# A change to a kernel

A Trainium2 kernel in raw Bass. Each change is traced through the code before it is run; then its result is given, and at the end why.

## The inputs

From the reference program:

~~~python
kernel_name = 'mk_xattn_ffn_d2_seqx_r8_1077e9'
~~~

The reference program's inputs, by name, type and shape:

~~~text
x: float32 [4, 256, 256]
ctx_2048: float32 [4, 1601, 256]
pos_BxS2: int32 [4, 1601]
itok_BxS_4096_4607: int32 [4, 256]
itok_BxS_0_1023: int32 [4, 256]
L0_xattn_Wq: float32 [2048, 256]
L0_xattn_Wk: float32 [512, 256]
L0_xattn_Wv: float32 [512, 256]
L0_xattn_Wo: float32 [256, 2048]
L0_xattn_q_norm_w: float32 [128]
L0_xattn_k_norm_w: float32 [128]
L0_ffn_gate_w: float32 [256, 32]
L0_ffn_w_gate: float32 [32, 256, 176]
L0_ffn_w_up: float32 [32, 256, 176]
L0_ffn_w_down: float32 [32, 176, 256]
L0_ffn_sw_gate: float32 [256, 352]
L0_ffn_sw_up: float32 [256, 352]
L0_ffn_sw_down: float32 [352, 256]
L1_xattn_W_kvc: float32 [256, 64]
L1_xattn_W_dq: float32 [256, 96]
L1_xattn_W_uq: float32 [96, 2048]
L1_xattn_W_qr: float32 [96, 1024]
L1_xattn_W_uk: float32 [64, 2048]
L1_xattn_W_kr: float32 [64, 64]
L1_xattn_W_uv: float32 [64, 2048]
L1_xattn_W_o: float32 [2048, 256]
L1_ffn_gate_w: float32 [256, 768]
L1_ffn_up_w: float32 [256, 768]
L1_ffn_down_w: float32 [768, 256]
L1_ffn_gate_scale: float32 [768]
L1_ffn_up_scale: float32 [768]
L1_ffn_down_scale: float32 [256]
~~~

## The kernel

This version passes the check below. Parts that the changes do not touch are left out, as marked.

~~~python
import concourse.bass as bass
from concourse import mybir
from contextlib import ExitStack
import numpy as np
F32 = mybir.dt.float32
# ... lines 6 to 11 stand in the diff
P = 128
B, S, D = 4, 256, 256
TOK = B * S
TT = TOK // P
CTX = 1601
DC = D // P
KVH, REP, HD = 4, 4, 128
# ... lines 19 to 25 left out
ROUND = 1.5 * 2 ** 23
# ... lines 27 to 33 left out
LOOKBACK = 8
WIN = LOOKBACK + 1
ROW = KVC + R1
CT = -(-CTX // P)
TAB_ROWS = LOOKBACK + CTX + LOOKBACK
BQ = P // H1
BLOCKS = TOK // BQ
BK = BQ * WIN
STEP_BLOCKS = 4
# ... lines 43 to 45 left out
NSTEP = BLOCKS // STEP_BLOCKS
FI = 768
FC = FI // P
E4M3_MAX = 448.0
QUANT_STEPS = 10
class Scope:
# ... lines 52 to 61 left out
    def sb(self, name, shape, dt=F32):
        return self.stack.enter_context(self.nc.sbuf_tensor(f"{self.name}_{name}", shape, dt))
    def ps(self, name, shape, dt=F32):
        return self.stack.enter_context(self.nc.psum_tensor(f"{self.name}_{name}", shape, dt))
    def sem(self, name):
        self.sems.append(self.nc.alloc_semaphore(name=f"{self.name}_{name}"))
        return self.sems[-1]
def wait(eng, sem, value):
    if not isinstance(value, int) or value > 0:
        eng.wait_ge(sem, value)
def prepare(nc, t, x):
    with Scope(nc, "prep") as sc:
# ... lines 74 to 76 left out
        ident = sc.sb("ident", [P, P])
# ... lines 78 to 94 left out
        rows = sc.sb("rows", [P, 2, CT, ROW])
        ones = sc.sb("ones", [P, 1])
# ... lines 97 to 99 left out
        ps = [sc.ps(f"k{i}", [P, 4, ROW]) for i in range(2)]
# ... lines 101 to 105 left out
        kv_in, kv_out, w_in, w_out, rows_out = ([sc.sem(f"{n}{i}") for i in range(2)] for n in ("kv_in", "kv_out", "w_in", "w_out", "rows_out"))
        WEIGHTS = [("wq_l", "wq_s", 4096), ("wkv_l", "wkv_s", 2048), ("wo_l", "wo_s", 4096)]
        with nc.Block() as block:
            @block.sync
            def _(sp):
# ... lines 111 to 124 left out
                for b in range(B):
# ... lines 126 to 136 left out
                    base, full = b * TAB_ROWS + LOOKBACK, (CT - 1) * P
# ... lines 138 to 201 left out
                def high(b):
                    for n in (2 * b, 2 * b + 1):
                        act.wait_ge(s["xT_done"], n + 1)
                        for c in range(DC):
                            wait(act, s[f"kv_lo{c}"], b - 1)
                        o = (n % 2) * P
                        nc.scalar.activation(kv32[:, b % 2, :, o:o + P], xT_ps[n % 2][:, :, :], ACT.Copy).then_inc(s["xT_used"], 1)
                    act.wait_ge(kv_in[b % 2], 16 * (b // 2 + 1))
                    act.wait_ge(s["xT_used"], 2 * b + 2)
                    wait(act, kv_out[b % 2], 16 * (b // 2))
                    for c in range(DC):
                        nc.scalar.activation(kvhl[:, b % 2, 0, c, :], kv32[:, b % 2, c, :], ACT.Copy).then_inc(s["kv_hi"], 1)
                def values(b):
                    wait(act, rows_out[b % 2], 32 * (b // 2))
                    for q in range(GROUPS_K):
                        m = min(4, CT - 4 * q)
                        act.wait_ge(s["k_done"], GROUPS_K * b + q + 1)
                        nc.scalar.activation(rows[:, b % 2, 4 * q:4 * q + m, 0:KVC], ps[(GROUPS_K * b + q) % 2][:, 0:m, 0:KVC],
                                             ACT.Copy).then_inc(s["k_values"], 1)
# ... lines 221 to 260 left out
                nc.gpsimd.tensor_tensor(mv[:, :, 1], mv[:, :, 1], nhalf[:, :], ALU.pow).then_inc(s["rstd_ready"], 1)
# ... lines 262 to 264 left out
                    nc.gpsimd.tensor_tensor(whl[i % 2][:, 1, :], w32[i % 2][:, :], whl[i % 2][:, 0, :], ALU.subtract).then_inc(s["w_lo"], 1)
# ... lines 266 to 285 left out
                def link(ins):
                    steps[0] += 1
                    ins.then_inc(s["angle"], 1)
                    dve.wait_ge(s["angle"], steps[0])
                def low(b):
                    dve.wait_ge(s["kv_hi"], DC * b + 1)
                    V.tensor_tensor(kvhl[:, b % 2, 1, 0, :], kv32[:, b % 2, 0, :], kvhl[:, b % 2, 0, 0, :], ALU.subtract).then_inc(s["kv_lo0"], 1)
# ... lines 293 to 343 left out
POOL_ORDER = [x for x in FIRST_GROUP if x[0] in ("KV", "Q")]
PER_GROUP = {"KV": PAIRS, "Q": 2, "KT": NB, "QT": 2, "AT": 2, "WO": 2}
ROPE_STEPS = 8
ROPE_STEPS_FIRST = 6
# ... lines 348 to 361 left out
def attend(nc, t, x, groups=GROUPS):
    with Scope(nc, "att") as sc:
# ... lines 364 to 366 left out
        wq = sc.sb("wq", [P, 2, 2, DC, REP * HD], BF16)
        wo = sc.sb("wo", [P, 2, 2, REP, D], BF16)
        kw, qw, ident = sc.sb("kw", [P, HD]), sc.sb("qw", [P, HD]), sc.sb("ident", [P, P])
# ... lines 370 to 382 left out
        V = sc.sb("V", [P, 2, KT, 2, HD], BF16)
# ... lines 384 to 403 left out
        load, wq_load, tab_load = ([sc.sem(f"{n}{i}") for i in range(2)] for n in ("load", "wq_load", "tab_load"))
        wo_load = [sc.sem(f"wo_load{i}") for i in range(2)]
        gathered, stored = ([sc.sem(f"{n}{i}") for i in range(2)] for n in ("gathered", "stored"))
# ... lines 407 to 425 left out
        with nc.Block() as block:
# ... lines 427 to 560 left out
                def tail(g):
                    bk, bn, _ = before.pop()
                    before.append((bk, bn, g - 1))
                    for i in range(3):
                        slot(i, g, 0, False, False, True)
# ... lines 566 to 694 left out
            def _(dve):
# ... lines 696 to 743 left out
                def slot(i, g, u, first, prep, last):
# ... lines 745 to 781 left out
            def _(pool):
# ... lines 783 to 806 left out
                def store(n):
                    pool.wait_ge(gathered[n % 2], 16 * (n // 2 + 1))
                    pool.dma_start(t["near_s"][n * P * WIN:(n + 1) * P * WIN, :].rearrange("(p j) c -> p (j c)", j=WIN), windows[:, n % 2, :]).then_inc(stored[n % 2], 16)
                pool.wait_ge(s["row_ready"], 2 + B)
                for n in range(TT):
                    wait(pool, stored[n % 2], 16 * (n // 2))
                    pool.indirect_dma_start(out=windows[:, n % 2, :], out_offset=None, in_=t["ktab_s"],
                                            in_offset=bass.IndirectOffsetOnAxis(ap=first_row[:, n:n + 1], axis=0)).then_inc(gathered[n % 2], 16)
# ... lines 815 to 817 left out
                for u in range(2):
                    pool.wait_ge(stored[u], 16 * (TT // 2))
# ... lines 820 to 837 stand in the diff
            def _(sp):
# ... lines 839 to 844 stand in the diff
                pool.wait_ge(s["half_set"], 1)
                pool.wait_ge(s["var_ready"], 1)
                nc.gpsimd.tensor_tensor(mv[:, :, 1], mv[:, :, 1], nhalf[:, :], ALU.pow).then_inc(s["rstd_ready"], 1)
            @block.tensor
            def _(pe):
                pe.wait_ge(s["ident_in"], 16)
                for n in range(TT):
                    pe.wait_ge(s["xn_ready"], n + 1)
                    wait(pe, s["t_lo"], n - 3)
                    for c in range(DC):
                        last = nc.tensor.transpose(ps[n % 4][:, c, :], xn[:, n, c * P:(c + 1) * P], ident[:, :])
                    last.then_inc(s["t_done"], 1)
            @block.scalar
            def _(act):
# ... lines 859 to 865 stand in the diff
                for n in range(TT):
                    nc.vector.bn_stats(stats[:, n, :], x[:, n, :]).then_inc(s["stat"], 1)
                for n in range(TT):
                    dve.wait_ge(s["stat"], n + 1)
                    nc.vector.bn_aggr(mv[:, n, :], stats[:, n, :]).then_inc(s["stat"], 1)
                dve.wait_ge(s["stat"], 2 * TT)
                nc.vector.tensor_scalar(mv[:, :, 1], mv[:, :, 1], LN_EPS, None, ALU.add).then_inc(s["var_ready"], 1)
# ... lines 873 to 887 stand in the diff
        gsel = sc.sb("gsel", [P, TT, GRP])
        few = sc.sb("few", [P, TT])
# ... lines 890 to 897 stand in the diff
            @block.tensor
            def _(pe):
                pe.wait_ge(s["gw_in"], 16)
# ... lines 901 to 904 left out
                pe.wait_ge(s["wide_in"], 64)
# ... lines 906 to 925 left out
            def _(dve):
                steps = [0]
                V = nc.vector
                def link(ins):
                    steps[0] += 1
                    ins.then_inc(s["step"], 1)
                    dve.wait_ge(s["step"], steps[0])
                def wide(ap, n):
                    return ap.to_broadcast([P, TT, n])
# ... lines 935 to 959 left out
                grouped = lambda a: a[:, :, :].rearrange("p t (g e) -> p t g e", g=GRP)
                link(V.tensor_tensor(grouped(logit), grouped(logit), spread, ALU.mult))
# ... lines 962 to 1119 stand in the diff
                        dve.wait_ge(s["quant"], done + k)
                    then(V.tensor_scalar(magic[:, :].bitcast(I32), w.bitcast(I32), 0x7F800000, None, ALU.bitwise_and), 1)
                    then(V.tensor_scalar(magic[:, :], magic[:, :], 2.0 ** -6, 1.5 * 2 ** 20, ALU.max, ALU.mult), 2)
                    then(V.tensor_tensor(y8[:, :], w, magic[:, :], ALU.add), 3)
                    then(V.tensor_tensor(y8[:, :], y8[:, :], magic[:, :], ALU.subtract), 4)
                    then(V.tensor_scalar(over[:, :], y8[:, :], E4M3_MAX, 3e38, ALU.is_gt, ALU.mult), 5)
                    then(V.tensor_scalar(magic[:, :], y8[:, :], -E4M3_MAX, 3e38, ALU.is_lt, ALU.mult), 6)
                    then(V.tensor_tensor(over[:, :], over[:, :], magic[:, :], ALU.add), 7)
# ... lines 1128 to 1146 stand in the diff
        DEPTH = 10
        wdq32, wdq = sc.sb("wdq32", [P, DC, QC]), sc.sb("wdq", [P, 2, DC, QC], BF16)
# ... lines 1149 to 1154 left out
        ident = sc.sb("ident", [P, P])
# ... lines 1156 to 1180 left out
        with nc.Block() as block:
            @block.sync
            def _(sp):
                for n in range(NSTEP):
                    wait(sp, s["o_done"], n - DEPTH + 1)
                    rows = t["near_s"][n * STEP_BLOCKS * BK:(n + 1) * STEP_BLOCKS * BK, :]
# ... lines 1187 to 1295 left out
                        wait(act, s["y_done"], tile - 1)
# ... lines 1297 to 1329 left out
            def _(dve):
# ... lines 1331 to 1333 left out
                V.tensor_tensor(wdq[:, 1, :, :], wdq32[:, :, :], wdq[:, 0, :, :], ALU.subtract).then_inc(s["w_lo"], 1)
# ... lines 1335 to 1341 left out
                def link(ins):
                    steps[0] += 1
                    ins.then_inc(s["mask"], 1)
                    dve.wait_ge(s["mask"], steps[0])
# ... lines 1346 to 1351 left out
                wide = [P, BLOCKS, WIN]
# ... lines 1353 to 1392 left out
                        dve.wait_ge(s["y_done"], tile + 1)
                        V.tensor_tensor(x[:, tile, :], b8[7][:, 0:D], x[:, tile, :], ALU.add).then_inc(s["added"], 1)
def feed_forward(nc, t, x, hhl, wq):
    with Scope(nc, "ffn") as sc:
        scales, dscale = sc.sb("scales", [P, 2, FC]), sc.sb("dscale", [P, D])
        silu, h = sc.sb("silu", [P, 2, SPAN]), sc.sb("h", [P, 2, SPAN])
        hs = sc.sb("hs", [P, 2, FC, TOK], BF16)
# ... lines 1400 to 1404 left out
        up_ps = [sc.ps(f"up{i}", [P, SPAN]) for i in range(4)]
        y_ps = [sc.ps(f"y{i}", [P, D]) for i in range(2)]
        with nc.Block() as block:
# ... lines 1408 to 1447 left out
            def _(dve):
                dve.wait_ge(s["in_"], 32)
                for f in range(STEPS):
                    for k in range(FC + 1):
# ... lines 1452 to 1458 left out
                        if k:
                            dve.wait_ge(s["h_hi"], q)
                            cols = slice(f * SPAN, (f + 1) * SPAN)
                            nc.vector.tensor_tensor(hs[:, 1, k - 1, cols], h[:, (q - 1) % 2, :], hs[:, 0, k - 1, cols], ALU.subtract).then_inc(s["h_lo"], 1)
                for n in range(TT):
                    dve.wait_ge(s["y_done"], n + 1)
                    wait(dve, s["added"], n - 1)
                    nc.vector.tensor_tensor(y[:, n % 2, :], y_ps[n % 2][:, :], dscale[:, :], ALU.mult).then_inc(s["scaled"], 1)
                    dve.wait_ge(s["scaled"], n + 1)
                    nc.vector.tensor_tensor(x[:, n, :], x[:, n, :], y[:, n % 2, :], ALU.add).then_inc(s["added"], 1)
def program(nc, t):
    def scratch(name, shape, dt):
        t[name] = nc.dram_tensor(name, shape, dt, kind="Internal").ap()
    scratch("kv_s", [B, P, 2 * DC * KP], BF16)
    scratch("tab_s", [B, P, 2 * KT * HALF], F32)
    scratch("wq_s", [KVH, P, 2, DC * REP * HD], BF16)
    scratch("wkv_s", [KVH, P, 2, DC * 2 * HD], BF16)
# ... lines 1476 to 1481 stand in the diff
        prepare(nc, t, x)
        attend(nc, t, x)
        with Scope(nc, "rest") as rest:
# ... lines 1485 to 1491 stand in the diff
    def rows(a, n):
        return np.ascontiguousarray(a.reshape(n, P, -1).transpose(1, 0, 2))
# ... lines 1494 to 1498 left out
    wq = np.asarray(i["L0_xattn_Wq"]).T.reshape(DC, P, KVH, REP * HD).transpose(1, 2, 0, 3)
# ... lines 1500 to 1502 left out
    gate, up, down = (np.asarray(i[f"L0_ffn_w_{n}"]) for n in ("gate", "up", "down"))
    sg, su = (np.asarray(i[f"L0_ffn_sw_{n}"]).reshape(D, 2, M).transpose(1, 0, 2) for n in ("gate", "up"))
    gate, up = np.concatenate([gate, sg]), np.concatenate([up, su])
    down = np.concatenate([down, np.asarray(i["L0_ffn_sw_down"]).reshape(2, M, D)])
# ... lines 1507 to 1518 left out
    wqr = np.asarray(i["L1_xattn_W_qr"]).reshape(QC, H1, R1)
    seg_ids = np.asarray(i["itok_BxS_0_1023"]).reshape(BLOCKS, BQ)
# ... lines 1521 to 1532 stand in the diff
        "pos_l": np.ascontiguousarray(pos.reshape(B * KT, P).T),
        "invf_l": np.broadcast_to((1.0 / 10000.0 ** (np.arange(0, HD, 2, dtype=np.float32) / HD)).astype(np.float32), (P, HALF)).copy(),
# ... lines 1535 to 1548 left out
        "segt_l": np.ascontiguousarray(seg_ids.reshape(TT, P).T.astype(np.int32)), "segq_l": seg_rows, "place_l": place, "own_l": own * np.float32(SCALE1), "own1_l": own,
        "f8_l": np.concatenate([chunks(i[f"L1_ffn_{n}_w"]).reshape(P, -1) for n in ("gate", "up", "down")], 1),
# ... lines 1551 to 1558 stand in the diff
def kernel(**inputs):
    import concourse.bacc as bacc
# ... lines 1561 to 1568 left out
~~~

## The check

Each version is built for the chip and then run in the instruction-level simulator with its race detector on. The run must end, and the outputs must be finite and agree with the reference within bounds. A version can fail by a data race, a semaphore race, a deadlock, NaN or inf, wrong values, a read of memory that it has not written, or a refusal by the build. The simulator fills memory that was never written with NaN and refuses most reads of bytes that still belong to an earlier tile.

## Change 1, to the kernel above

~~~diff
--- before.py
+++ after.py
@@ -6,6 +6,7 @@
 BF16 = mybir.dt.bfloat16
 I32 = mybir.dt.int32
 U32 = mybir.dt.uint32
+F16 = mybir.dt.float16
 ALU = mybir.AluOpType
 ACT = mybir.ActivationFunctionType
 AX = mybir.AxisListType
@@ -820,18 +821,30 @@
 E_ALL, TOPK, GRP, TOP_GRP = 32, 6, 4, 2
 M = 176
 EXPERTS = E_ALL + 2
-UP_ROWS = [(0, 64), (64, 64), (128, M - 128)]
-UP_COLS = [(0, 128), (128, 128), (256, 64 + M - 128)]
-UPW = UP_COLS[-1][0] + UP_COLS[-1][1]
+GU = 2 * M
+REST = M - P
+WA = DC * GU + D
+NSLOT = 80
+assert NSLOT >= (TOK * TOPK + E_ALL * (P - 1)) // P
+EMPTY = TOK
+FAR = 16384.0
+DOWN_HALF = 0.5 - 1.0 / 256
+SHARED = 2 * TT
+JOBS = SHARED + NSLOT
+WRING, XRING, YRING = 4, 6, 4
+CONST = {}
+for _name, _width in (("tri", P), ("before", E_ALL), ("upto", E_ALL), ("lane", P), ("slot", NSLOT), ("tokm", TT), ("zero", D)):
+    CONST[_name] = slice(sum(c.stop - c.start for c in CONST.values()), sum(c.stop - c.start for c in CONST.values()) + _width)
+NCONST = CONST["zero"].stop
+NCAST = CONST["upto"].stop
 SPAN = 512
 STEPS = TOK // SPAN
-assert NSTEP == EXPERTS - 2
-def normalize(nc, t, name, x, hhl, h32=None, loads=()):
+def normalize(nc, t, name, x, hhl, h32=None, loads=(), rows=None):
     with Scope(nc, name) as sc:
         xn = sc.sb("xn", [P, TT, D])
         stats, mv, nhalf, ident = sc.sb("stats", [P, TT, 6]), sc.sb("mv", [P, TT, 2]), sc.sb("nhalf", [P, TT]), sc.sb("ident", [P, P])
         ps = [sc.ps(f"t{i}", [P, DC, P]) for i in range(4)]
-        names = ["ident_in", "half_set", "stat", "var_ready", "rstd_ready", "xn_ready", "t_done", "t_hi", "t_lo"]
+        names = ["ident_in", "half_set", "stat", "var_ready", "rstd_ready", "xn_ready", "t_done", "t_hi", "t_lo", "rows_out"]
         s = {n: sc.sem(n) for n in names}
         with nc.Block() as block:
             @block.sync
@@ -839,6 +852,10 @@
                 sp.dma_start(ident[:, :], t["ident_l"]).then_inc(s["ident_in"], 16)
                 for dst, src, loaded in loads:
                     sp.dma_start(dst, src).then_inc(loaded, 16)
+                if rows is not None:
+                    sp.wait_ge(s["xn_ready"], TT)
+                    sp.dma_start(rows[0:TOK, :].rearrange("(n p) d -> p n d", p=P), xn[:, :, :]).then_inc(s["rows_out"], 16)
+                    sp.wait_ge(s["rows_out"], 16)
             @block.gpsimd
             def _(pool):
                 nc.gpsimd.memset(nhalf[:, :], -0.5).then_inc(s["half_set"], 1)
@@ -859,7 +876,8 @@
                 for n in range(TT):
                     act.wait_ge(s["t_done"], n + 1)
                     if h32 is not None:
-                        nc.scalar.activation(h32[:, :, n * P:(n + 1) * P], ps[n % 4][:, :, :], ACT.Copy)
+                        nc.scalar.activation(h32[:, :, n * P:(n + 1) * P], ps[n % 4][:, :, :], ACT.Copy).then_inc(s["t_lo"], 1)
+                        continue
                     nc.scalar.activation(hhl[:, 0, :, n * P:(n + 1) * P], ps[n % 4][:, :, :], ACT.Copy).then_inc(s["t_hi"], 1)
             @block.vector
             def _(dve):
@@ -873,15 +891,14 @@
                 dve.wait_ge(s["rstd_ready"], 1)
                 for n in range(TT):
                     nc.vector.tensor_scalar(xn[:, n, :], x[:, n, :], mv[:, n, 0:1], mv[:, n, 1:2], ALU.subtract, ALU.mult).then_inc(s["xn_ready"], 1)
-                for n in range(TT):
+                for n in range(TT if h32 is None else 0):
                     dve.wait_ge(s["t_hi"], n + 1)
                     nc.vector.tensor_tensor(hhl[:, 1, :, n * P:(n + 1) * P], ps[n % 4][:, :, :], hhl[:, 0, :, n * P:(n + 1) * P],
                                             ALU.subtract).then_inc(s["t_lo"], 1)
-def route(nc, t, x, hhl, gates, wabs, wvo, loads):
+def route(nc, t, x, h32, sel, selb, gates, wabs, wvo, loads):
     with Scope(nc, "route") as sc:
-        h32 = sc.sb("h32", [P, DC, TOK])
         gw = sc.sb("gw", [P, DC, E_ALL])
-        logit, sig, sel = (sc.sb(n, [P, TT, E_ALL]) for n in ("logit", "sig", "sel"))
+        logit, sig = (sc.sb(n, [P, TT, E_ALL]) for n in ("logit", "sig"))
         strict, same, pa, pb = (sc.sb(n, [P, TT, E_ALL]) for n in ("strict", "same", "pa", "pb"))
         best = sc.sb("best", [P, TT, 8])
         gmax = sc.sb("gmax", [P, TT, 8])
@@ -890,8 +907,8 @@
         uqT, ukT, uvT, wo1 = (sc.sb(n, [P, H1, w]) for n, w in (("uqT", QC), ("ukT", KVC), ("uvT", KVC), ("wo1", D)))
         s = {n: sc.sem(n) for n in ["gw_in", "logits_done", "sig_ready", "step", "wide_in", "a_done", "a_used"]}
         EPG = E_ALL // GRP
-        normalize(nc, t, "norm2", x, hhl, h32, [(gw[:, :, :], t["gate_w_l"], s["gw_in"])] + [
-            (dst[:, :, :], t[src], s["wide_in"]) for dst, src in ((uqT, "uqT_l"), (ukT, "ukT_l"), (uvT, "uvT_l"), (wo1, "wo1_l"))] + loads)
+        normalize(nc, t, "norm2", x, None, h32, [(gw[:, :, :], t["gate_w_l"], s["gw_in"])] + [
+            (dst[:, :, :], t[src], s["wide_in"]) for dst, src in ((uqT, "uqT_l"), (ukT, "ukT_l"), (uvT, "uvT_l"), (wo1, "wo1_l"))] + loads, t["xrow_s"])
         ps = sc.ps("logits", [P, TT, E_ALL])
         a_ps = [sc.ps(f"a{i}", [P, 512]) for i in range(4)]
         with nc.Block() as block:
@@ -962,158 +979,266 @@
                 link(V.tensor_scalar(gsel[:, :, :], gsel[:, :, :], 1e30, -1e30, ALU.mult, ALU.add))
                 link(V.tensor_tensor(grouped(logit), grouped(logit), spread, ALU.add))
                 choose(logit, E_ALL, TOPK, E_ALL, sel[:, :, :])
-                link(V.tensor_tensor(sel[:, :, :], sel[:, :, :], sig[:, :, :], ALU.mult))
-                link(V.reduce_sum(few[:, :], sel[:, :, :], AX.X))
+                link(V.tensor_copy(selb[:, :, :], sel[:, :, :]))
+                link(V.tensor_tensor(pa[:, :, :], sel[:, :, :], sig[:, :, :], ALU.mult))
+                link(V.reduce_sum(few[:, :], pa[:, :, :], AX.X))
                 link(V.reciprocal(few[:, :], few[:, :]))
-                link(V.memset(gates[:, :, E_ALL:EXPERTS], 1.0))
-                link(V.tensor_tensor(gates[:, :, 0:E_ALL], sel[:, :, :], wide(few[:, :].unsqueeze(2), E_ALL), ALU.mult))
-def experts(nc, t, x, hhl, wabs, wvo, wq):
+                link(V.tensor_tensor(gates[:, :, :], pa[:, :, :], wide(few[:, :].unsqueeze(2), E_ALL), ALU.mult))
+def experts(nc, t, x, wabs, wvo, wq):
     with Scope(nc, "moe") as sc:
-        gates = sc.sb("gates", [P, TT, EXPERTS])
+        sel, gates = sc.sb("sel", [P, TT, E_ALL]), sc.sb("gates", [P, TT, E_ALL])
+        selb = sc.sb("selb", [P, TT, E_ALL], BF16)
+        h32 = sc.sb("h32", [P, DC, TOK])
+        const, cast, ones = sc.sb("const", [P, NCONST]), sc.sb("cast", [P, NCAST], BF16), sc.sb("ones", [P, P], BF16)
+        ident = sc.sb("ident", [P, P])
         NQ = 3 * DC * FI
-        PART = NQ // NSTEP
+        PARTS = NSLOT * 2 // 5
+        PART = NQ // PARTS
         w8 = sc.sb("w8", [P, NQ])
         magic, y8, over = sc.sb("magic", [P, PART]), sc.sb("y8", [P, PART]), sc.sb("over", [P, PART])
         wq_flat = wq[:, :, :].rearrange("p k n -> p (k n)")
-        up32, down32 = sc.sb("up32", [P, 2, DC, UPW]), sc.sb("down32", [P, 2, 2, D])
-        up, down = sc.sb("up", [P, 2, 2, DC, UPW], BF16), sc.sb("down", [P, 2, 2, 2, D], BF16)
-        silu = sc.sb("silu", [P, 2, 3, SPAN])
-        h = sc.sb("h", [P, 2, 2, SPAN])
-        hs = sc.sb("hs", [P, 2, 2, 2, SPAN], BF16)
-        R = M - P
-        names = ["w8_in", "quant",
-                 "w_hi", "w_lo", "up_done", "silu_done", "h_done", "h_hi", "h_lo", "y_done", "added"]
+        tiles_of = sc.sb("tiles_of", [E_ALL, P], BF16)
+        raw = sc.sb("raw", [E_ALL, P])
+        last_tile, begun = sc.sb("last_tile", [E_ALL, 1]), sc.sb("begun", [E_ALL, NSLOT], BF16)
+        expert_of = sc.sb("expert_of", [1, NSLOT], I32)
+        base = sc.sb("base", [P, E_ALL])
+        v = sc.sb("v", [P, TT, E_ALL])
+        first8 = sc.sb("first8", [P, TT, 8])
+        slot, tile_no, lane_no = (sc.sb(n, [P, TT, TOPK]) for n in ("slot", "tile_no", "lane_no"))
+        slot_row = sc.sb("slot_row", [P, TT * TOPK], U32)
+        lane_hot, tile_hot = sc.sb("lane_hot", [P, 2, TOPK, P], F16), sc.sb("tile_hot", [P, 2, TOPK, NSLOT], F16)
+        token_row = sc.sb("token_row", [P, NSLOT], U32)
+        share = sc.sb("share", [P, TT, TOPK])
+        hit = sc.sb("hit", [P, TT, E_ALL])
+        shared_a, shared_b = sc.sb("shared_a", [P, 2, WA]), sc.sb("shared_b", [REST, 2, D])
+        wa, wb = sc.sb("wa", [P, WRING, WA]), sc.sb("wb", [REST, WRING, D])
+        xg = sc.sb("xg", [P, XRING, D])
+        xT = sc.sb("xT", [P, 3, DC, P])
+        silu, h = sc.sb("silu", [P, 2, M]), sc.sb("h", [P, 2, 2 * P])
+        hT = sc.sb("hT", [P, 3, 2, P])
+        ysb = sc.sb("ysb", [P, YRING, D])
+        names = ["w8_in", "const_in", "shared_in", "ident_in", "zero_out", "ones_set", "pad_set", "cast_done",
+                 "rank_done", "count_done", "tiles_ready", "base_done", "begun_ready", "expert_done", "expert_ready", "index",
+                 "hot", "table_part", "table_ready", "slots_ready",
+                 "xt_done", "xt_sb", "up_done", "silu_done", "h_done", "ht_done", "ht_sb", "y_done", "y_sb", "added", "quant", "share_step"]
         s = {n: sc.sem(n) for n in names}
-        load = [sc.sem(f"load{i}") for i in range(2)]
-        TILES_STEP = SPAN // P
-        def weights_of(e, u):
-            src_u, src_d = (t[n][bass.ds(e, 1)] if not isinstance(e, int) else t[n][e:e + 1] for n in ("up_l", "down_l"))
-            return ((up32[:, u, :, :], src_u.rearrange("e p c n -> p (e c) n")), (down32[:, u, :, :], src_d.rearrange("e p c n -> p (e c) n")))
-        route(nc, t, x, hhl, gates, wabs, wvo, [(dst, src, load[0]) for dst, src in weights_of(0, 0)] + [
-            (dst, src, load[1]) for dst, src in weights_of(1, 1)] + [(w8[:, :], t["f8_l"], s["w8_in"])])
-        up_ps = [sc.ps(f"up{i}", [P, SPAN]) for i in range(6)]
-        y_ps = [sc.ps(f"y{i}", [P, 2, D]) for i in range(2)]
-        def each_pair(eng, expert, tail=None):
-            expert(0, 0, True)
-            expert(1, 1, False)
-            with eng.Fori(1, EXPERTS // 2) as p:
-                expert(2 * p, 0, False)
-                expert(2 * p + 1, 1, False)
-            if tail:
-                tail(STEPS * EXPERTS)
+        load, stored, gathered = ([sc.sem(f"{n}{i}") for i in range(r)] for n, r in (("load", WRING), ("stored", YRING), ("gathered", XRING)))
+        route(nc, t, x, h32, sel, selb, gates, wabs, wvo, [
+            (const[:, :], t["const_l"], s["const_in"]), (ident[:, :], t["ident_l"], s["ident_in"])] + [
+            (shared_a[:, e, :], t["wa_l"][E_ALL + e], s["shared_in"]) for e in range(2)] + [
+            (shared_b[:, e, :], t["wb_l"][E_ALL + e], s["shared_in"]) for e in range(2)] + [(w8[:, :], t["f8_l"], s["w8_in"])])
+        xt_ps = [sc.ps(f"xt{i}", [P, 512]) for i in range(2)]
+        up_ps = [sc.ps(f"up{i}", [P, GU]) for i in range(2)]
+        ht_ps = [sc.ps(f"ht{i}", [P, 2, P]) for i in range(2)]
+        y_ps = [sc.ps(f"y{i}", [P, D]) for i in range(2)]
+        rank_ps = xt_ps[0][:, 0:TT * E_ALL].rearrange("p (n e) -> p n e", n=TT)
+        count_ps, base_ps, last_ps = xt_ps[1][0:E_ALL, 0:P], xt_ps[1][:, P:P + E_ALL], xt_ps[1][0:E_ALL, P + E_ALL:P + 2 * E_ALL]
+        expert_ps, token_ps = xt_ps[1][0:E_ALL, 192:192 + NSLOT], xt_ps[1][:, 272:272 + NSLOT]
         with nc.Block() as block:
             @block.sync
             def _(sp):
-                def fetch(e, u):
-                    sp.wait_ge(s["w_lo"], 2 * e - 2)
-                    for dst, src in weights_of(e, u):
-                        sp.dma_start(dst, src).then_inc(load[u], 16)
-                fetch(2, 0)
-                fetch(3, 1)
-                with sp.Fori(2, EXPERTS // 2) as p:
-                    fetch(2 * p, 0)
-                    fetch(2 * p + 1, 1)
+                sp.wait_ge(s["const_in"], 16)
+                sp.dma_start(t["xrow_s"][EMPTY:EMPTY + 1, :], const[0:1, CONST["zero"]]).then_inc(s["zero_out"], 16)
+                sp.wait_ge(s["expert_ready"], 1)
+                def fetch(i, u):
+                    e = sp.value_load(expert_of[0:1, i:i + 1] if isinstance(i, int) else expert_of[0:1, bass.ds(i, 1)], min_val=0, max_val=E_ALL - 1)
+                    sp.dma_start(wa[:, u, :], t["wa_l"][bass.ds(e, 1)].rearrange("e p n -> p (e n)")).then_inc(load[u], 16)
+                    sp.dma_start(wb[:, u, :], t["wb_l"][bass.ds(e, 1)].rearrange("e p n -> p (e n)")).then_inc(load[u], 16)
+                for u in range(WRING):
+                    fetch(u, u)
+                with sp.Fori(1, NSLOT // WRING) as r:
+                    for u in range(WRING):
+                        sp.wait_ge(s["y_done"], r * WRING + (SHARED + u - WRING + 1))
+                        fetch(r * WRING + u, u)
             @block.gpsimd
             def _(pool):
-                def split(e, u, first):
-                    pool.wait_ge(s["w_hi"], 2 * e + 1)
-                    nc.gpsimd.tensor_tensor(up[:, u, 1, :, :], up32[:, u, :, :], up[:, u, 0, :, :], ALU.subtract).then_inc(s["w_lo"], 1)
-                    pool.wait_ge(s["w_hi"], 2 * e + 2)
-                    nc.gpsimd.tensor_tensor(down[:, u, 1, :, :], down32[:, u, :, :], down[:, u, 0, :, :], ALU.subtract).then_inc(s["w_lo"], 1)
-                each_pair(pool, split)
-            def unit_parts():
-                return ((0, P), (1, R))
+                nc.gpsimd.memset(ones[:, :], 1.0).then_inc(s["ones_set"], 1)
+                nc.gpsimd.memset(h[:, :, :], 0.0).then_inc(s["pad_set"], 1)
+                pool.wait_ge(s["zero_out"], 16)
+                pool.wait_ge(s["table_ready"], 1)
+                for i in range(NSLOT):
+                    wait(pool, s["xt_done"], i - XRING + 1)
+                    pool.indirect_dma_start(out=xg[:, i % XRING, :], out_offset=None, in_=t["xrow_s"],
+                                            in_offset=bass.IndirectOffsetOnAxis(ap=token_row[:, i:i + 1], axis=0)).then_inc(gathered[i % XRING], 16)
+                for u in range(YRING):
+                    pool.wait_ge(stored[u], 16 * (NSLOT // YRING))
+                pool.wait_ge(s["slots_ready"], 1)
+                for q in range(TT * TOPK):
+                    g = NSLOT + q
+                    if q < XRING:
+                        pool.wait_ge(s["xt_done"], g - XRING + 1)
+                    else:
+                        pool.wait_ge(s["added"], SHARED + q - XRING + 1)
+                    pool.indirect_dma_start(out=xg[:, g % XRING, :], out_offset=None, in_=t["y_s"],
+                                            in_offset=bass.IndirectOffsetOnAxis(ap=slot_row[:, q:q + 1], axis=0)).then_inc(gathered[g % XRING], 16)
             @block.tensor
             def _(pe):
-                def gate_up(q, hf, e, u):
-                    if hf == 0:
-                        pe.wait_ge(s["w_lo"], 2 * e + 1)
-                    for k, (c0, n) in enumerate(UP_COLS):
-                        o = up_ps[3 * hf + k][0:n, :]
-                        wait(pe, s["h_done"], 3 * (q - 2) + k + 1)
-                        for c in range(DC):
-                            for a, w in ((0, 0), (0, 1), (1, 0)):
-                                last = nc.tensor.matmul(o, up[:, u, w, c, c0:c0 + n], hhl[:, a, c, hf * SPAN:(hf + 1) * SPAN],
-                                                        start=(c, a, w) == (0, 0, 0), stop=(c, a) == (DC - 1, 1))
-                        last.then_inc(s["up_done"], 1)
-                def down_rows(q, hf, e, u):
-                    pe.wait_ge(s["w_lo"], 2 * e + 2)
-                    pe.wait_ge(s["h_lo"], 2 * q + 2)
-                    for m in range(TILES_STEP):
-                        if m % 2 == 0:
-                            wait(pe, s["added"], TILES_STEP * (q - 1) + m + 2)
-                        o = y_ps[m // 2][:, m % 2, :]
-                        for part, n in unit_parts():
-                            for a, w in ((0, 0), (0, 1), (1, 0)):
-                                last = nc.tensor.matmul(o, hs[0:n, hf, a, part, m * P:(m + 1) * P], down[0:n, u, w, part, :],
-                                                        start=(part, a, w) == (0, 0, 0), stop=(part, a) == (1, 1))
-                        if m % 2:
-                            last.then_inc(s["y_done"], 1)
-                def expert(e, u, first):
-                    q = STEPS * e
-                    gate_up(q, 0, e, u)
-                    if not first:
-                        down_rows(q - 1, 1, e - 1, 1 - u)
-                    gate_up(q + 1, 1, e, u)
-                    down_rows(q, 0, e, u)
-                each_pair(pe, expert, lambda q: down_rows(q - 1, 1, EXPERTS - 1, 1))
+                def rank_and_count():
+                    pe.wait_ge(s["ones_set"], 1)
+                    for n in range(TT):
+                        last = nc.tensor.matmul(count_ps, selb[:, n, :], ones[:, :], start=n == 0, stop=n == TT - 1)
+                    last.then_inc(s["count_done"], 1)
+                    pe.wait_ge(s["cast_done"], 1)
+                    for n in range(TT):
+                        for m in range(n):
+                            nc.tensor.matmul(rank_ps[:, n, :], ones[:, :], selb[:, m, :], start=m == 0, stop=False)
+                        last = nc.tensor.matmul(rank_ps[:, n, :], cast[:, CONST["tri"]], selb[:, n, :], start=n == 0, stop=True)
+                    last.then_inc(s["rank_done"], 1)
+                    pe.wait_ge(s["tiles_ready"], 1)
+                    nc.tensor.matmul(base_ps, tiles_of[:, :], cast[0:E_ALL, CONST["before"]], start=True, stop=True)
+                    nc.tensor.matmul(last_ps, cast[0:E_ALL, CONST["upto"]], tiles_of[:, 0:E_ALL], start=True, stop=True).then_inc(s["base_done"], 1)
+                def experts_of_tiles():
+                    pe.wait_ge(s["begun_ready"], 1)
+                    nc.tensor.matmul(expert_ps, ones[0:E_ALL, 0:E_ALL], begun[:, :], start=True, stop=True).then_inc(s["expert_done"], 1)
+                def table(n):
+                    pe.wait_ge(s["hot"], n + 1)
+                    if n == 0:
+                        pe.wait_ge(s["expert_ready"], 1)
+                    for k in range(TOPK):
+                        last = nc.tensor.matmul(token_ps, lane_hot[:, n % 2, k, :], tile_hot[:, n % 2, k, :], start=(n, k) == (0, 0), stop=(n, k) == (TT - 1, TOPK - 1))
+                    last.then_inc(s["table_part"], 1)
+                def turn_rows(i):
+                    pe.wait_ge(gathered[i % XRING], 16 * (i // XRING + 1))
+                    wait(pe, s["xt_sb"], i - 1)
+                    for c in range(DC):
+                        last = nc.tensor.transpose(xt_ps[i % 2][:, c * P:(c + 1) * P], xg[:, i % XRING, c * P:(c + 1) * P], ident[:, :])
+                    last.then_inc(s["xt_done"], 1)
+                def gate_up(j):
+                    i = j - SHARED
+                    wait(pe, s["h_done"], j - 1)
+                    if i >= 0:
+                        pe.wait_ge(s["xt_sb"], i + 1)
+                        pe.wait_ge(load[i % WRING], 32 * (i // WRING + 1))
+                    for c in range(DC):
+                        rows = xT[:, i % 3, c, :] if i >= 0 else h32[:, c, j // 2 * P:(j // 2 + 1) * P]
+                        w = wa[:, i % WRING, :] if i >= 0 else shared_a[:, j % 2, :]
+                        last = nc.tensor.matmul(up_ps[j % 2][:, :], rows, w[:, c * GU:(c + 1) * GU], start=c == 0, stop=c == DC - 1)
+                    last.then_inc(s["up_done"], 1)
+                def turn_hidden(j):
+                    pe.wait_ge(s["h_done"], j + 1)
+                    wait(pe, s["ht_sb"], j - 1)
+                    for c in range(2):
+                        last = nc.tensor.transpose(ht_ps[j % 2][:, c, :], h[:, j % 2, c * P:(c + 1) * P], ident[:, :])
+                    last.then_inc(s["ht_done"], 1)
+                def down(j):
+                    i = j - SHARED
+                    pe.wait_ge(s["ht_sb"], j + 1)
+                    wait(pe, s["added"], min(j - 1, SHARED))
+                    wait(pe, s["y_sb"], i - 1)
+                    wd = wa[:, i % WRING, DC * GU:WA] if i >= 0 else shared_a[:, j % 2, DC * GU:WA]
+                    we = wb[:, i % WRING, :] if i >= 0 else shared_b[:, j % 2, :]
+                    nc.tensor.matmul(y_ps[j % 2][:, :], hT[:, j % 3, 0, :], wd, start=True, stop=False)
+                    nc.tensor.matmul(y_ps[j % 2][:, :], hT[0:REST, j % 3, 1, :], we, start=False, stop=True).then_inc(s["y_done"], 1)
+                rank_and_count()
+                pe.wait_ge(s["shared_in"], 64)
+                pe.wait_ge(s["ident_in"], 16)
+                for j in range(JOBS + 2):
+                    if j < JOBS:
+                        gate_up(j)
+                    if j == 0:
+                        experts_of_tiles()
+                    if j < TT:
+                        table(j)
+                    if 0 <= j + 2 - SHARED < NSLOT:
+                        turn_rows(j + 2 - SHARED)
+                    if 0 <= j - 2:
+                        down(j - 2)
+                    if 0 <= j - 1 < JOBS:
+                        turn_hidden(j - 1)
             @block.scalar
             def _(act):
-                def weights_high(e, u):
-                    act.wait_ge(load[u], 32 * (e // 2 + 1) if isinstance(e, int) else 32 * ((e - u) // 2 + 1))
-                    wait(act, s["up_done"], 6 * (e - 1))
-                    nc.scalar.activation(up[:, u, 0, :, :], up32[:, u, :, :], ACT.Copy).then_inc(s["w_hi"], 1)
-                    wait(act, s["y_done"], 4 * (e - 1))
-                    nc.scalar.activation(down[:, u, 0, :, :], down32[:, u, :, :], ACT.Copy).then_inc(s["w_hi"], 1)
-                def gates_of(q, hf):
-                    for k, (_, n) in enumerate(UP_ROWS):
-                        act.wait_ge(s["up_done"], 3 * q + k + 1)
-                        wait(act, s["h_done"], 3 * (q - 2) + k + 1)
-                        nc.scalar.activation(silu[64:64 + n, hf, k, :], up_ps[3 * hf + k][0:n, :], ACT.Silu).then_inc(s["silu_done"], 1)
-                def high(q, hf):
-                    for part, n in unit_parts():
-                        act.wait_ge(s["h_done"], 3 * q + 2 + part)
-                        wait(act, s["y_done"], 2 * (q - 1))
-                        nc.scalar.activation(hs[0:n, hf, 0, part, :], h[0:n, hf, part, :], ACT.Copy).then_inc(s["h_hi"], 1)
-                def expert(e, u):
-                    q = STEPS * e
-                    gates_of(q, 0)
-                    high(q, 0)
-                    if not (isinstance(e, int) and e == EXPERTS - 1):
-                        weights_high(e + 1, 1 - u)
-                    gates_of(q + 1, 1)
-                    high(q + 1, 1)
-                weights_high(0, 0)
-                expert(0, 0)
-                expert(1, 1)
-                with act.Fori(1, EXPERTS // 2 - 1) as p:
-                    expert(2 * p, 0)
-                    expert(2 * p + 1, 1)
-                expert(EXPERTS - 2, 0)
-                expert(EXPERTS - 1, 1)
+                def gate(j):
+                    act.wait_ge(s["up_done"], j + 1)
+                    wait(act, s["h_done"], j - 1)
+                    nc.scalar.activation(silu[:, j % 2, :], up_ps[j % 2][:, 0:M], ACT.Silu).then_inc(s["silu_done"], 1)
+                def rows_turned(i):
+                    act.wait_ge(s["xt_done"], i + 1)
+                    wait(act, s["up_done"], SHARED + i - 2)
+                    nc.scalar.activation(xT[:, i % 3, :, :], xt_ps[i % 2][:, 0:DC * P].rearrange("p (c n) -> p c n", c=DC), ACT.Copy).then_inc(s["xt_sb"], 1)
+                def result(i):
+                    act.wait_ge(s["y_done"], SHARED + i + 1)
+                    wait(act, stored[i % YRING], 16 * (i // YRING))
+                    nc.scalar.activation(ysb[:, i % YRING, :], y_ps[i % 2][:, :], ACT.Copy).then_inc(s["y_sb"], 1)
+                def store(i):
+                    act.wait_ge(s["y_sb"], i + 1)
+                    act.dma_start(t["y_s"][i * P:(i + 1) * P, :], ysb[:, i % YRING, :]).then_inc(stored[i % YRING], 16)
+                for j in range(JOBS + 2):
+                    if j < JOBS:
+                        gate(j)
+                    if 0 <= j + 2 - SHARED < NSLOT:
+                        rows_turned(j + 2 - SHARED)
+                    if 0 <= j - 2 - SHARED:
+                        result(j - 2 - SHARED)
+                    if 0 <= j - 3 - SHARED:
+                        store(j - 3 - SHARED)
+                store(NSLOT - 1)
             @block.vector
             def _(dve):
                 V = nc.vector
-                def hidden(q, hf):
-                    for k, (r0, n) in enumerate(UP_ROWS):
-                        dve.wait_ge(s["silu_done"], 3 * q + k + 1)
-                        if k == 0:
-                            wait(dve, s["h_lo"], 2 * (q - 1))
-                        out = h[r0 % P:r0 % P + n, hf, r0 // P, :]
-                        nc.vector.tensor_tensor(out, up_ps[3 * hf + k][64:64 + n, :], silu[64:64 + n, hf, k, :], ALU.mult).then_inc(s["h_done"], 1)
-                def low(q, hf):
-                    for part, n in unit_parts():
-                        dve.wait_ge(s["h_hi"], 2 * q + part + 1)
-                        nc.vector.tensor_tensor(hs[0:n, hf, 1, part, :], h[0:n, hf, part, :], hs[0:n, hf, 0, part, :], ALU.subtract).then_inc(s["h_lo"], 1)
-                def add(q, hf, e):
-                    for m in range(TILES_STEP):
-                        tile = TILES_STEP * hf + m
-                        dve.wait_ge(s["y_done"], 2 * q + m // 2 + 1)
-                        wait(dve, s["added"], TILES_STEP * (q - 1) + m + 1)
-                        g = gates[:, tile, e:e + 1] if isinstance(e, int) else gates[:, tile, bass.ds(e, 1)]
-                        nc.vector.scalar_tensor_tensor(x[:, tile, :], y_ps[m // 2][:, m % 2, :], g, x[:, tile, :], ALU.mult, ALU.add).then_inc(s["added"], 1)
+                steps = [0]
+                def link(ins):
+                    steps[0] += 1
+                    ins.then_inc(s["index"], 1)
+                    dve.wait_ge(s["index"], steps[0])
+                def wide(ap):
+                    return ap.to_broadcast([P, TT, E_ALL])
+                def tiles_and_slots():
+                    dve.wait_ge(s["const_in"], 16)
+                    V.tensor_copy(cast[:, :], const[:, 0:NCAST]).then_inc(s["cast_done"], 1)
+                    dve.wait_ge(s["count_done"], 1)
+                    link(V.tensor_scalar(raw[:, :], count_ps, 1.0 / P, DOWN_HALF, ALU.mult, ALU.add))
+                    V.tensor_scalar(tiles_of[:, :], raw[:, :], ROUND, -ROUND, ALU.add, ALU.add).then_inc(s["tiles_ready"], 1)
+                    dve.wait_ge(s["base_done"], 1)
+                    link(V.tensor_copy(last_tile[:, :], last_ps[:, 0:1]))
+                    V.tensor_scalar(begun[:, :], const[0:E_ALL, CONST["slot"]], last_tile[:, 0:1], None, ALU.is_ge).then_inc(s["begun_ready"], 1)
+                    link(V.tensor_scalar(base[:, :], base_ps, -1.0, FAR, ALU.mult, ALU.add))
+                    dve.wait_ge(s["rank_done"], 1)
+                    link(V.scalar_tensor_tensor(v[:, :, :], rank_ps, -1.0, wide(base[:, :].unsqueeze(1)), ALU.mult, ALU.add))
+                    link(V.tensor_tensor(v[:, :, :], v[:, :, :], sel[:, :, :], ALU.mult))
+                    for n in range(TT):
+                        last = V.max(first8[:, n, :], v[:, n, :])
+                    link(last)
+                    link(V.tensor_scalar(slot[:, :, :], first8[:, :, 0:TOPK], -1.0, FAR, ALU.mult, ALU.add))
+                    link(V.tensor_scalar(tile_no[:, :, :], slot[:, :, :], 1.0 / P, -DOWN_HALF, ALU.mult, ALU.add))
+                    link(V.tensor_scalar(tile_no[:, :, :], tile_no[:, :, :], ROUND, -ROUND, ALU.add, ALU.add))
+                    link(V.scalar_tensor_tensor(lane_no[:, :, :], tile_no[:, :, :], -float(P), slot[:, :, :], ALU.mult, ALU.add))
+                    V.tensor_copy(slot_row[:, :], slot[:, :, :].rearrange("p n k -> p (n k)")).then_inc(s["slots_ready"], 1)
+                    dve.wait_ge(s["expert_done"], 1)
+                    V.tensor_scalar(expert_of[:, :], expert_ps[0:1, :], float(E_ALL - 1), None, ALU.min).then_inc(s["expert_ready"], 1)
+                def hot(n):
+                    wait(dve, s["table_part"], n - 1)
+                    for k in range(TOPK):
+                        V.tensor_scalar(lane_hot[:, n % 2, k, :], const[:, CONST["lane"]], lane_no[:, n, k:k + 1], None, ALU.is_equal)
+                        tok = CONST["tokm"].start + n
+                        last = V.tensor_scalar(tile_hot[:, n % 2, k, :], const[:, CONST["slot"]], tile_no[:, n, k:k + 1], const[:, tok:tok + 1], ALU.is_equal, ALU.mult)
+                    last.then_inc(s["hot"], 1)
+                def token_table():
+                    dve.wait_ge(s["table_part"], TT)
+                    V.tensor_scalar(token_row[:, :], token_ps, float(EMPTY), None, ALU.add).then_inc(s["table_ready"], 1)
+                def hidden(j):
+                    dve.wait_ge(s["silu_done"], j + 1)
+                    wait(dve, s["ht_done"], j - 1)
+                    if j < 2:
+                        dve.wait_ge(s["pad_set"], 1)
+                    V.tensor_tensor(h[:, j % 2, 0:M], up_ps[j % 2][:, M:GU], silu[:, j % 2, :], ALU.mult).then_inc(s["h_done"], 1)
+                def hidden_turned(j):
+                    dve.wait_ge(s["ht_done"], j + 1)
+                    wait(dve, s["y_done"], j - 2)
+                    V.tensor_copy(hT[:, j % 3, :, :], ht_ps[j % 2][:, :, :]).then_inc(s["ht_sb"], 1)
+                def add_shared(j):
+                    dve.wait_ge(s["y_done"], j + 1)
+                    wait(dve, s["added"], j)
+                    V.tensor_tensor(x[:, j // 2, :], x[:, j // 2, :], y_ps[j % 2][:, :], ALU.add).then_inc(s["added"], 1)
+                def shares(k):
+                    done = 3 * k
+                    def then(ins, m):
+                        ins.then_inc(s["share_step"], 1)
+                        dve.wait_ge(s["share_step"], done + m)
+                    then(V.tensor_tensor(hit[:, :, :], v[:, :, :], wide(first8[:, :, k:k + 1]), ALU.is_equal), 1)
+                    then(V.tensor_tensor(hit[:, :, :], hit[:, :, :], gates[:, :, :], ALU.mult), 2)
+                    then(V.reduce_sum(share[:, :, k], hit[:, :, :], AX.X), 3)
                 def quantize(n):
-                    part = bass.ds(PART * n, PART)
+                    part = slice(PART * n, PART * n + PART)
                     w, done = w8[:, part], QUANT_STEPS * n
                     def then(ins, k):
                         ins.then_inc(s["quant"], 1)
@@ -1128,19 +1253,36 @@
                     then(V.tensor_scalar(over[:, :], over[:, :], 10.0, None, ALU.mult), 8)
                     then(V.scalar_tensor_tensor(y8[:, :], y8[:, :], 1.0, over[:, :], ALU.mult, ALU.add), 9)
                     then(V.tensor_tensor(wq_flat[:, part], y8[:, :], over[:, :], ALU.subtract), QUANT_STEPS)
-                dve.wait_ge(s["w8_in"], 16)
-                def expert(e, u, first):
-                    q = STEPS * e
-                    hidden(q, 0)
-                    low(q, 0)
-                    if not first:
-                        add(q - 1, 1, e - 1)
-                    hidden(q + 1, 1)
-                    low(q + 1, 1)
-                    add(q, 0, e)
-                    if not isinstance(e, int):
-                        quantize(e - 2)
-                each_pair(dve, expert, lambda q: add(q - 1, 1, EXPERTS - 1))
+                def add_row(q):
+                    g = NSLOT + q
+                    n, k = divmod(q, TOPK)
+                    dve.wait_ge(gathered[g % XRING], 16 * (g // XRING + 1))
+                    dve.wait_ge(s["added"], SHARED + q)
+                    V.scalar_tensor_tensor(x[:, n, :], xg[:, g % XRING, :], share[:, n, k:k + 1], x[:, n, :], ALU.mult, ALU.add).then_inc(s["added"], 1)
+                tiles_and_slots()
+                part = 0
+                for j in range(JOBS + 2):
+                    if j < TT:
+                        hot(j)
+                    if j < JOBS:
+                        hidden(j)
+                    if 0 <= j - 2 < SHARED:
+                        add_shared(j - 2)
+                    if 0 <= j - 1 < JOBS:
+                        hidden_turned(j - 1)
+                    if j == TT:
+                        token_table()
+                    if SHARED + 4 <= j < SHARED + 4 + TOPK:
+                        shares(j - SHARED - 4)
+                    if j >= SHARED + 12 and j % 2 == 0 and part < PARTS:
+                        if part == 0:
+                            dve.wait_ge(s["w8_in"], 16)
+                        quantize(part)
+                        part += 1
+                assert part == PARTS
+                dve.wait_ge(s["share_step"], 3 * TOPK)
+                for q in range(TT * TOPK):
+                    add_row(q)
 def window_attention(nc, t, x, hhl, wabs, wvo):
     with Scope(nc, "win") as sc:
         HB = 2
@@ -1476,6 +1618,8 @@
     scratch("wo_s", [KVH, P, 2, REP * D], BF16)
     scratch("ktab_s", [B * TAB_ROWS, ROW], F32)
     scratch("mean_s", [B, ROW], F32)
+    scratch("xrow_s", [TOK + 1, D], F32)
+    scratch("y_s", [NSLOT * P, D], F32)
     scratch("near_s", [TOK * WIN, ROW], F32)
     with Scope(nc, "all") as top:
         x = top.sb("x", [P, TT, D])
@@ -1485,7 +1629,7 @@
             hhl = rest.sb("hhl", [P, 2, DC, TOK], BF16)
             wq = rest.sb("wq", [P, 3, DC * FI], BF16)
             wabs, wvo = rest.sb("wabs", [QC, H1, KVC]), rest.sb("wvo", [P, H1 // 2, D])
-            experts(nc, t, x, hhl, wabs, wvo, wq)
+            experts(nc, t, x, wabs, wvo, wq)
             window_attention(nc, t, x, hhl, wabs, wvo)
             feed_forward(nc, t, x, hhl, wq)
 def layout(i):
@@ -1521,12 +1665,15 @@
     seg_rows = np.ascontiguousarray(np.repeat(seg_ids, H1, 1).T.astype(np.int32))
     place = np.broadcast_to(np.arange(WIN, dtype=np.float32) - LOOKBACK, (P, WIN)).copy()
     own = np.repeat(np.repeat(np.eye(BQ, dtype=np.float32), H1, 0), WIN, 1)
-    ups = np.zeros((EXPERTS, D, UPW), np.float32)
-    for (r0, n), (c0, _) in zip(UP_ROWS, UP_COLS):
-        ups[:, :, c0:c0 + n] = gate[:, :, r0:r0 + n]
-        ups[:, :, c0 + 64:c0 + 64 + n] = up[:, :, r0:r0 + n]
-    downs = np.zeros((EXPERTS, 2 * P, D), np.float32)
-    downs[:, :M] = down
+    gate_up = np.concatenate([gate, up], -1).reshape(EXPERTS, DC, P, GU).transpose(0, 2, 1, 3).reshape(EXPERTS, P, DC * GU)
+    weights_a = np.concatenate([gate_up, down[:, :P]], -1)
+    table = np.zeros((P, NCONST), np.float32)
+    table[:, CONST["tri"]] = np.triu(np.ones((P, P), np.float32), 1)
+    table[:E_ALL, CONST["before"]] = P * np.triu(np.ones((E_ALL, E_ALL), np.float32), 1)
+    table[:E_ALL, CONST["upto"]] = np.triu(np.ones((E_ALL, E_ALL), np.float32))
+    table[:, CONST["lane"]] = np.arange(P)
+    table[:, CONST["slot"]] = np.arange(NSLOT)
+    table[:, CONST["tokm"]] = np.arange(P)[:, None] + P * np.arange(TT) - EMPTY
     return {
         "x_l": rows(np.asarray(i["x"]).reshape(TOK, D), TT),
         "ctx_l": ctx,
@@ -1551,8 +1698,9 @@
         "scales_l": np.ascontiguousarray(np.stack([np.asarray(i[f"L1_ffn_{n}_scale"]).reshape(FC, P) for n in ("gate", "up")]).transpose(2, 0, 1)),
         "dscale_l": np.broadcast_to(np.asarray(i["L1_ffn_down_scale"]), (P, D)).copy(),
         "gate_w_l": np.ascontiguousarray(np.asarray(i["L0_ffn_gate_w"]).reshape(DC, P, E_ALL).transpose(1, 0, 2)),
-        "up_l": np.ascontiguousarray(ups.reshape(EXPERTS, DC, P, UPW).transpose(0, 2, 1, 3)),
-        "down_l": np.ascontiguousarray(downs.reshape(EXPERTS, 2, P, D).transpose(0, 2, 1, 3)),
+        "wa_l": np.ascontiguousarray(weights_a),
+        "wb_l": np.ascontiguousarray(down[:, P:]),
+        "const_l": table,
         "kw_l": np.ascontiguousarray(np.broadcast_to(np.asarray(i["L0_xattn_k_norm_w"]), (P, HD))),
         "qw_l": np.ascontiguousarray(np.broadcast_to(np.asarray(i["L0_xattn_q_norm_w"]), (P, HD))),
     }
~~~

### Trace

1. Hunks in order.
 - Imports: adds `F16`.
 - Constants: 80 slots of 128 lanes, `SHARED` = 16, `JOBS` = 96, rings 4/6/4, and `CONST` columns tri, before, upto, lane, slot, tokm, zero (664 in all, the first 192 cast).
 - `normalize`: an optional store of `xn` to `xrow_s`; the h32 path now signals `t_lo`.
 - `route`: `h32`, `sel` and `selb` come from outside; gates have 32 columns.
 - `experts`: rewritten as a sorted, gathered expert pass with new SBUF tiles, eight PSUM tensors, new semaphores and five engine programs.
 - `quantize`: static parts, then `add_row`.
 - `program`, `layout`: scratch `xrow_s`, `y_s`; inputs `wa_l`, `wb_l`, `const_l`.

2. `normalize`. The row store waits `xn_ready` = 8, then `rows_out` = 16, so `xn` outlives the DMA. With h32, PE waits `t_lo` ≥ n-3 before reusing `ps[n % 4]`, and ScalarE now raises `t_lo` once per tile. For n = 4 the wait is 1, the copy of tile 0. Closed by `.then_inc(s["t_lo"], 1)`. Row 1024 of `xrow_s` is written by the zero DMA, and Pool waits `zero_out` before it gathers.

3. Index arithmetic. A count c gives c/128 + 0.49609, rounded: 0→0, 1→1, 128→1, 129→2, a ceiling. Total tiles are at most (6144 + 4064)/128 = 79.75, so at most 79 and 80 slots suffice. `v` = 16384 - base - rank stays positive for chosen experts and is 0 elsewhere. Six distinct maxima give six slots. The floor uses -0.49609: slot 127 gives 0.496→0, slot 128 gives 0.504→1. Token values minus 1024 lie in -1024..-1, exact in F16; an empty lane sums to 0 and becomes row 1024. Values close.

4. Accumulation bits. `rank_ps`, n = 1: m = 0 starts, then tri adds. Clearing the bank's bits leaves finished n = 0 data alone, as the Trainium skill's PSUM page says. `token_ps` starts once at (0, 0) and ends at (7, 5). Does another start land on xt1 in between? `experts_of_tiles()` comes before `table(0)`, and `turn_rows` first runs at j = 14, after `table(7)`. Closed.

5. PSUM space: xt 2, up 2, ht 2, y 2 make eight tensors, each at most one 2 KiB bank (`up` is 1408 bytes). Even at a bank apiece they fill exactly eight. `route` has closed its scope by then.

6. Small tensors sharing bank xt1: count 0:128, base 128:160, last 160:192, expert 192:272, token 272:352. PE writes and VectorE reads here must be ordered by bank and quadrant, not only by address.
 - count: VectorE reads `count_ps`, then `tiles_ready` lets PE write base and last. Ordered.
 - base, last: `base_done` is on the second matmul; VectorE reads `last_ps` after it. Ordered.
 - expert: PE runs `pe.wait_ge(s["begun_ready"], 1)` and writes `expert_ps`, partitions 0-31. The increment sits on the write of `begun`. The next VectorE line is `link(V.tensor_scalar(base[:, :], base_ps, -1.0, FAR, ALU.mult, ALU.add))`, which reads all 128 partitions of xt1.
 Does anything hold PE until that read is done? PE before the wait: `rank_and_count`, `shared_in`, `ident_in`, and `gate_up(0)`, which reads only h32 and `shared_a` and needs nothing from VectorE. No semaphore raised after the base read is awaited by PE before this matmul. Suspicion stands.
 - token: `table(0)` waits `expert_ready`, raised by the reader of `expert_ps`. Ordered.

7. Timing of the pair. When `begun_ready` rises, PE may already be parked at the wait, since `gate_up(0)` needs no index. The matmul then writes 80 columns in partitions 0-31 of xt1 while VectorE starts its next instruction, the base read. The PSUM page says TensorE writing and VectorE reading one bank × quadrant together raises a collision even at disjoint columns, and that the hardware does not arbitrate. The byte ranges do not overlap, so only the bank rule is violated. The `expert_ready` wait in `table(0)`, whose columns also differ from those read, protects against the same kind of conflict; the earlier line lacks the equivalent.

8. Other banks. `up_ps[j % 2]`: ScalarE reads it, `silu_done` releases VectorE, and `h_done` ≥ j-1 releases PE two jobs later. `ht_ps`: PE waits `ht_sb` ≥ j-1. `y_ps`: job 17 waits `added` ≥ 16, job 18 (i = 2) waits `y_sb` ≥ 1. `xt_ps[0]` first holds ranks; `turn_rows(0)` follows a gather that follows `table_ready`, after the rank read. These close.

9. SBUF rings. `xT[i % 3]`: ScalarE waits `up_done` ≥ 14 + i, thus past gate_up of job 16 + i - 3. `hT[j % 3]`: `y_done` ≥ j-2, past `down(j-3)`. `wa[u]`: slot i waits `y_done` ≥ i + 13, past job i + 12, which is slot i-4; for i = 79 that is 92. `xg`: gather 6 waits `xt_done` ≥ 1; gather 80 waits 75; q = 6 waits `added` ≥ 17, the end of `add_row(0)`. `ysb`: `result(4)` waits stored = 16. All close.

10. Deadlock. At j = 50 PE's `gate_up(50)` needs `xt_sb` 35, from `rows_turned(34)` in ScalarE's trip 48; that needs `up_done` 48. `down(48)` needs `ht_sb` 49, VectorE trip 49, after `ht_done` 49 from PE trip 49. `hidden_turned(49)` in trip 50 needs PE's `turn_hidden(49)`, issued after `down(48)`. Waits point backwards. At the end `store(79)` gives each `stored` 20 × 16 = 320, as Pool waits. No cycle.

11. Reads before writes and operands. `h` padding is set under `pad_set`; `expert_of` is written before `value_load`; `slot_row` before `slots_ready`; `share` before `add_row`, through `share_step` 18. GpSimd touches no PSUM. Scalar pairs in `hot` are both fp32. `quantize` runs at even j from 28 to 90: 32 parts of 144 columns, 4608 in all, and the assertion holds. Register use by `value_load` inside `Fori` depends on left-out builder behaviour and is not judged.

12. Weighing. Index values, rings and counts hold on the printed lines. The one unclosed item is in step 6: PE's write to `expert_ps` and VectorE's read of `base_ps` share bank xt1, quadrant 0, with no order between them. `begun_ready` is signalled one instruction too early to cover that read. The check counts a PSUM bank conflict as a data race, so the forecast is a race report there; the doubt is whether the detector works by bank and catches this short window.

Verdict before the run: it fails with a data race (chance of passing: 36 in 100).

### Result

The version failed with a data race.

~~~text
PsumBankConflict: PSUM bank conflict (core 0): PE WRITE(moe_xt1) and the earlier DVE READ(moe_xt1) both use PSUM bank 1, partitions 0-31, and nothing orders them: the earlier instruction is DVE instruction #2334 and engine PE is only synchronized with DVE instructions through #2333.
Prior Instruction I-14692 : DVE TensorScalarPtr out=[dt.float32@moe_base_set:[[32, 128], [1, 32]]] in=[dt.float32@moe_xt1_set+128:[[512, 128], [1, 32]], -1, 16384] op0=AluOpType.mult reverse0=False op1=AluOpType.add reverse1=False apply_transpose=False is_tensor_scalar_addr=False is_scalar_tensor_tensor=False is_tensor_tensor_scan=False negate_second_output=False  update:S[moe_index]++1
Current Instruction I-12094 :  PE Matmult wait:S[moe_begun_ready]>=1 out=[dt.float32@moe_xt1_set+192:[[512, 32], [1, 80]]] in=[dt.bfloat16@moe_begun_set:[[80, 32], [1, 80]], dt.bfloat16@moe_ones_set:[[128, 32], [1, 32]]] start_tensor_calc=True stop_tensor_calc=True tile_size=(32, 32) tile_position=(0, 0)  update:S[moe_expert_done]++1
~~~

## Trying a fix

Steps 6, 7 and 12 found this pair. DVE #2334 (I-14692) reads `base_ps` at column 128 of `moe_xt1`; PE's `expert_ps` write (I-12094), column 192, awaits only `begun_ready`, covering DVE through #2333. The base read has to complete before `begun` is written.

~~~diff
--- before.py
+++ after.py
@@ -1191,6 +1191,6 @@
                     dve.wait_ge(s["base_done"], 1)
                     link(V.tensor_copy(last_tile[:, :], last_ps[:, 0:1]))
+                    link(V.tensor_scalar(base[:, :], base_ps, -1.0, FAR, ALU.mult, ALU.add))
                     V.tensor_scalar(begun[:, :], const[0:E_ALL, CONST["slot"]], last_tile[:, 0:1], None, ALU.is_ge).then_inc(s["begun_ready"], 1)
-                    link(V.tensor_scalar(base[:, :], base_ps, -1.0, FAR, ALU.mult, ALU.add))
                     dve.wait_ge(s["rank_done"], 1)
                     link(V.scalar_tensor_tensor(v[:, :, :], rank_ps, -1.0, wide(base[:, :].unsqueeze(1)), ALU.mult, ALU.add))
~~~

`link` makes VectorE wait for the base read before it issues the write of `begun`, so `begun_ready` now covers both reads of bank `moe_xt1`. No semaphore total changes, and the base read needs only `base_done`, already awaited, so no new cycle arises. The other readers of the two index banks are already ordered by `tiles_ready`, `expert_ready` and `table_ready`. The main doubt is a later fault in gathers, register loads or values that this early stop hid. Chance of passing: 80 in 100.

The patched version passed the check.

The pass confirms that the reported conflict is gone and that no other fault stops this check. The patch cures the fault: the `base_ps` read has finished before `begun_ready` can rise. The rule asks only that this read finish before PE writes `expert_ps`; finishing it before `begun` is written is one way to get that, not the only one. It gives up only the overlap of that read with the `expert_ps` matmul, which the bank rule forbids anyway. The rest of the change stays, and the printed lines show no second place to mend. The patched version was not run on a chip.

## Why change 1 failed

The deciding rule is on the Trainium skill's PSUM page: accesses of two engines are kept apart by bank and 32-partition quadrant, not by address. Before the change this pass had no index results packed into one bank, so there was no such pair to order.

A run on the chip could go wrong too. The page reports `PSUM_COLLISION` and mostly wrong data for a read that meets a TensorE write. Whether the two overlap in time there is not shown; wrong `base` values would send rows to wrong slots.

The trace in hindsight. The forecast was right, though it left 36 in 100 for a pass. Steps 6 and 7 decide the case and hold: step 6 followed the semaphore to the uncovered read, and step 7 added that disjoint columns still collide.

The result settles step 12's doubt: the detector goes by bank and quadrant, and reports a missing order.

Step 11 left `value_load` inside `Fori` unjudged. The patched version keeps that code and passed, so the build and the simulator accept it. Step 8 took each of the other PSUM tensors to have its own bank, where step 5 showed only that a bank apiece would fit. The message prints the bank of `moe_xt1` alone, so their placement is not shown; the pass shows no unordered conflict on them.

To carry over. When several small PSUM results share one bank, check that any two engines' accesses to the same bank and quadrant are ordered, reads and other columns included. For a TensorE write, its waits, together with any all-engine barrier in between, must cover every earlier VectorE or ScalarE access there; one wait need not cover them all.
